# Start-up reordering: constant loads moved to ACT's DMA queue, first quantise and transpose moved ahead of weight preparation, first key stores and loads shared between SP and ACT

A Trainium2 kernel in raw Bass, reviewed for correctness before it was run.

## The reference

~~~python
import numpy as np
import jax
import jax.numpy as jnp
def _softmax(x, axis=-1):
    return jax.nn.softmax(x, axis=axis)
def _gelu(x):
    return jax.nn.gelu(x, approximate=True)
def _silu(x):
    return jax.nn.silu(x)
def _sigmoid(x):
    return jax.nn.sigmoid(x)
def _layernorm(x, axis=-1, eps=1e-05):
    m = jnp.mean(x, axis=axis, keepdims=True)
    v = jnp.var(x, axis=axis, keepdims=True)
    return (x - m) / jnp.sqrt(v + eps)
def _scatter_add(tgt, idx, src, axis=0):
    return tgt.at[idx].add(src)
def _segment_sum(src, seg, n):
    return jax.ops.segment_sum(src, seg, n)
kernel_name = 'mk_seq_postln_d1_jaxref_r4_6ea376'
def setup_inputs(seed: int=0):
    np.random.seed(seed)
    _w = jnp.asarray
    def _L0_attn_setup():
        import jax, jax.numpy as jnp
        import numpy as np
        import math
        H = 16
        def quant4(x):
            xs = jax.lax.stop_gradient(x)
            ma = jnp.maximum(jnp.max(jnp.abs(xs), axis=-1, keepdims=True), 1e-06)
            q = jnp.clip(jnp.round(xs / ma * 7.0), -8.0, 7.0)
            return x + jax.lax.stop_gradient(q * ma / 7.0 - xs)
        def ternary_weight(w):
            thresh = jax.lax.stop_gradient(0.05 * jnp.mean(jnp.abs(w)))
            sign = jnp.where(jnp.abs(w) < thresh, 0.0, jnp.sign(w))
            alpha = jnp.mean(jnp.abs(w), axis=1, keepdims=True)
            return sign * alpha + (w - jax.lax.stop_gradient(w))
        def rotary(t, n):
            half = t.shape[-1] // 2
            inv = 1.0 / 10000.0 ** (jnp.arange(half, dtype=t.dtype) / half)
            ang = jnp.arange(n, dtype=t.dtype)[:, None] * inv
            c, s = (jnp.cos(ang), jnp.sin(ang))
            t1, t2 = (t[..., ::2], t[..., 1::2])
            return jnp.concatenate([t1 * c - t2 * s, t1 * s + t2 * c], axis=-1)
        key = jax.random.key(seed)
        k1, k2, k3, k4 = jax.random.split(key, 4)
        B, N, d, r = (2, 512, 256, 32)
        dk = d // H
        x = jax.random.normal(k1, (B, N, d), dtype=jnp.float32)
        Wqkv_w = jax.random.normal(k2, (d, d), dtype=jnp.float32) / math.sqrt(d)
        Wqkv_b = jnp.zeros((d,), dtype=jnp.float32)
        U = jax.random.normal(k3, (dk, r), dtype=jnp.float32) / math.sqrt(dk)
        Wo_w = jax.random.normal(k4, (d, d), dtype=jnp.float32) / math.sqrt(d)
        return {'x': x, 'Wqkv_w': Wqkv_w, 'Wqkv_b': Wqkv_b, 'U': U, 'Wo_w': Wo_w}
    _L0_attn_in = _L0_attn_setup()
    def _L0_ffn_setup():
        import jax, jax.numpy as jnp
        import numpy as np
        D_IN, D_HID = (256, 1024)
        def _ternary(key, shape):
            return jax.random.randint(key, shape, -1, 2).astype(jnp.float32)
        def _tlin(x, w, s):
            return jnp.einsum('bsi,oi->bso', x, w) * s
        key = jax.random.key(seed)
        ks = jax.random.split(key, 12)
        inv = lambda fan: 1.0 / np.sqrt(fan).astype(np.float32)
        return {'x': jax.random.normal(ks[0], (4, 512, D_IN), dtype=jnp.float32), 'w1_w': _ternary(ks[1], (D_HID, D_IN)), 'w1_s': jax.random.uniform(ks[2], (D_HID,), dtype=jnp.float32) * inv(D_IN), 'w2_w': _ternary(ks[3], (D_HID, D_IN)), 'w2_s': jax.random.uniform(ks[4], (D_HID,), dtype=jnp.float32) * inv(D_IN), 'h1_w': _ternary(ks[5], (D_HID, D_HID)), 'h1_s': jax.random.uniform(ks[6], (D_HID,), dtype=jnp.float32) * inv(D_HID), 'h2_w': _ternary(ks[7], (D_HID, D_HID)), 'h2_s': jax.random.uniform(ks[8], (D_HID,), dtype=jnp.float32) * inv(D_HID), 'w3_w': _ternary(ks[9], (D_IN, D_HID)), 'w3_s': jax.random.uniform(ks[10], (D_IN,), dtype=jnp.float32) * inv(D_HID)}
    _L0_ffn_in = _L0_ffn_setup()
    _d = {'L0_attn_x': _L0_attn_in['x'], 'L0_attn_Wqkv_w': _L0_attn_in['Wqkv_w'], 'L0_attn_Wqkv_b': _L0_attn_in['Wqkv_b'], 'L0_attn_U': _L0_attn_in['U'], 'L0_attn_Wo_w': _L0_attn_in['Wo_w'], 'L0_ffn_w1_w': _L0_ffn_in['w1_w'], 'L0_ffn_w1_s': _L0_ffn_in['w1_s'], 'L0_ffn_w2_w': _L0_ffn_in['w2_w'], 'L0_ffn_w2_s': _L0_ffn_in['w2_s'], 'L0_ffn_h1_w': _L0_ffn_in['h1_w'], 'L0_ffn_h1_s': _L0_ffn_in['h1_s'], 'L0_ffn_h2_w': _L0_ffn_in['h2_w'], 'L0_ffn_h2_s': _L0_ffn_in['h2_s'], 'L0_ffn_w3_w': _L0_ffn_in['w3_w'], 'L0_ffn_w3_s': _L0_ffn_in['w3_s']}
    _x0 = _d['L0_attn_x']
    _d['L0_attn_x'] = jax.random.normal(jax.random.fold_in(jax.random.key(seed), 1), (1, 4096, 256), dtype=_x0.dtype)
    del _x0
    return _d
def reference(L0_attn_x, L0_attn_Wqkv_w, L0_attn_Wqkv_b, L0_attn_U, L0_attn_Wo_w, L0_ffn_w1_w, L0_ffn_w1_s, L0_ffn_w2_w, L0_ffn_w2_s, L0_ffn_h1_w, L0_ffn_h1_s, L0_ffn_h2_w, L0_ffn_h2_s, L0_ffn_w3_w, L0_ffn_w3_s):
    def _L0_attn_ref(x, Wqkv_w, Wqkv_b, U, Wo_w):
        import jax, jax.numpy as jnp
        import numpy as np
        import math
        H = 16
        def quant4(x):
            xs = jax.lax.stop_gradient(x)
            ma = jnp.maximum(jnp.max(jnp.abs(xs), axis=-1, keepdims=True), 1e-06)
            q = jnp.clip(jnp.round(xs / ma * 7.0), -8.0, 7.0)
            return x + jax.lax.stop_gradient(q * ma / 7.0 - xs)
        def ternary_weight(w):
            thresh = jax.lax.stop_gradient(0.05 * jnp.mean(jnp.abs(w)))
            sign = jnp.where(jnp.abs(w) < thresh, 0.0, jnp.sign(w))
            alpha = jnp.mean(jnp.abs(w), axis=1, keepdims=True)
            return sign * alpha + (w - jax.lax.stop_gradient(w))
        def rotary(t, n):
            half = t.shape[-1] // 2
            inv = 1.0 / 10000.0 ** (jnp.arange(half, dtype=t.dtype) / half)
            ang = jnp.arange(n, dtype=t.dtype)[:, None] * inv
            c, s = (jnp.cos(ang), jnp.sin(ang))
            t1, t2 = (t[..., ::2], t[..., 1::2])
            return jnp.concatenate([t1 * c - t2 * s, t1 * s + t2 * c], axis=-1)
        B, N, d = x.shape
        h = H
        dk = d // h
        proj = quant4(x) @ ternary_weight(Wqkv_w).T + Wqkv_b
        q = proj.reshape(B, N, h, dk).transpose(0, 2, 1, 3)
        k = proj.reshape(B, h, N, dk)
        v = proj.reshape(B, h, N, dk)
        q, k = (rotary(q, N), rotary(k, N))
        ql, kl = (q @ U, k @ U)
        att = jnp.einsum('bhnr,bhmr->bhnm', ql, kl) / math.sqrt(dk)
        y = jax.nn.softmax(att, axis=-1) @ v
        y = y.transpose(0, 2, 1, 3).reshape(B, N, d)
        return quant4(y) @ ternary_weight(Wo_w).T
    def _L0_ffn_ref(x, w1_w, w1_s, w2_w, w2_s, h1_w, h1_s, h2_w, h2_s, w3_w, w3_s):
        import jax, jax.numpy as jnp
        import numpy as np
        D_IN, D_HID = (256, 1024)
        def _ternary(key, shape):
            return jax.random.randint(key, shape, -1, 2).astype(jnp.float32)
        def _tlin(x, w, s):
            return jnp.einsum('bsi,oi->bso', x, w) * s
        h = jax.nn.silu(_tlin(x, w1_w, w1_s)) * _tlin(x, w2_w, w2_s)
        h = jax.nn.gelu(_tlin(h, h1_w, h1_s), approximate=False)
        h = jax.nn.gelu(_tlin(h, h2_w, h2_s), approximate=False)
        return _tlin(h, w3_w, w3_s)
    x = L0_attn_x
    x = _layernorm(x + _L0_attn_ref(x, L0_attn_Wqkv_w, L0_attn_Wqkv_b, L0_attn_U, L0_attn_Wo_w), axis=-1)
    x = _layernorm(x + _L0_ffn_ref(x, L0_ffn_w1_w, L0_ffn_w1_s, L0_ffn_w2_w, L0_ffn_w2_s, L0_ffn_h1_w, L0_ffn_h1_s, L0_ffn_h2_w, L0_ffn_h2_s, L0_ffn_w3_w, L0_ffn_w3_s), axis=-1)
    return x
_drawn_inputs = setup_inputs
def setup_inputs(seed=0):
    import zlib
    import numpy as np
    out = dict(_drawn_inputs(seed))
    spreads = {'L0_attn_Wqkv_b': (0.0, 0.1)}
    factors = {'L0_ffn_w1_w': 8.0,
     'L0_ffn_w1_s': 8.0,
     'L0_ffn_w2_w': 8.0,
     'L0_ffn_w2_s': 8.0,
     'L0_ffn_h1_w': 8.0,
     'L0_ffn_h1_s': 8.0,
     'L0_ffn_h2_w': 8.0,
     'L0_ffn_h2_s': 8.0,
     'L0_ffn_w3_w': 8.0,
     'L0_ffn_w3_s': 8.0}
    for name, (base, spread) in spreads.items():
        noise = np.random.default_rng([zlib.crc32(name.encode()), seed]).standard_normal(out[name].shape)
        drawn = base * np.exp(spread * noise) if base else spread * noise
        out[name] = jnp.asarray(drawn.astype(out[name].dtype))
    for name, factor in factors.items():
        out[name] = (out[name] * factor).astype(out[name].dtype)
    return out
~~~

## The kernel before

This version passed the check below.

Parts that the change does not touch are left out, as marked.

~~~python
from contextlib import ExitStack
import numpy as np
import concourse.bass as bass
from concourse import mybir
F32, F32R, BF16, I32 = mybir.dt.float32, mybir.dt.float32r, mybir.dt.bfloat16, mybir.dt.int32
ALU = mybir.AluOpType
ACT = mybir.ActivationFunctionType
AX = mybir.AxisListType
P = 128
N, D, H = 4096, 256, 16
DK = D // H
HALF = DK // 2
NT = N // P
QW = 512
NQ = N // QW
TQ = QW // P
HT = NT // H
KT = N // P
DC = D // P
HID = 1024
HC = HID // P
VW = 32
BL = 4
NBLK = H // BL
KQ = 8
KEYS = KQ * P
QPB = KT // KQ
PAIRS = 2 * KT
NB_ALL = NQ * NBLK
SLOTS = 3
RING = 6
ROUND = 1.5 * 2.0 ** 23
EPS = 1e-5
YS = 2
XB, FB = 3, 4
WCHUNKS = (2 * DC * HID + 2 * HC * HID + HC * D) // QW
SUM_LOW, SUM_HIGH = 1e-26, 1e37
SHIFT = 0.04
WPIECES = [2 * DC * HID // QW, HC * HID // QW, HC * HID // QW, HC * D // QW]
XT, PR, KT_, KG, KN, KM, QT_, QN = "XT", "PR", "KT", "KG", "KN", "KM", "QT", "QN"
BEFORE = [(XT, 0, 0), (PR, 0, 0), (PR, 1, 0), (KT_, 0, 0), (KT_, 1, 0), (XT, 0, 1), (KG, 0, 0), (KG, 1, 0),
          (QT_, 0, 0), (QT_, 1, 0), (PR, 0, 1), (PR, 1, 1), (KN, 0, 0), (QN, 0, 0), (KT_, 0, 1), (KT_, 1, 1),
          (KG, 0, 1), (KG, 1, 1), (KN, 0, 1), (KM, 0, 1), (XT, 0, 2), (PR, 0, 2), (PR, 1, 2)]
SETUP_AT = {}
# ... lines 45 to 55 left out
AFTER = {(PR, 1, 0): [("keys", 0), ("quantise", 1), ("queries", 0)], (QN, 0, 0): [("quantise", 2)], (KM, 0, NQ - 1): [("queries", 1)]}
# ... lines 57 to 62 left out
USE = {_v: _k for _k, _v in enumerate(BEFORE + [SETUP_AT[_u] for _u in sorted(SETUP_AT)])}
assert len(USE) == len(BEFORE) + len(SETUP_AT)
SETUP_UNITS = max(SETUP_AT) + 4
KEYS_AT, CONSTS_AT = {1: 24, 2: 56, 3: 88}, {1: 27, 2: 59, 3: 91}
class Steps:
    def __init__(self, eng, sem, base=0):
        self.eng, self.sem, self.base, self.n = eng, sem, base, 0
    def did(self, ins):
        ins.then_inc(self.sem, 1)
        self.n += 1
    def settle(self):
        self.eng.wait_ge(self.sem, self.base + self.n)
def postln_block(nc, a, out):
    ctx = ExitStack()
    with ctx:
        def sb(name, shape, dt):
            return ctx.enter_context(nc.sbuf_tensor(name, shape, dt))
        def sem(name):
            return ctx.enter_context(nc.semaphore(name))
        KSD = nc.dram_tensor("KSD", (H, 2 * DK + 1, N), F32).ap()
        QSD = nc.dram_tensor("QSD", (H, 2 * DK + 2, N), F32).ap()
        ident = sb("ident", [P, P], F32)
        identb = sb("identb", [P, P], BF16)
        sgn = sb("sgn", [P, 2, DC, D], BF16)
        alpha = sb("alpha", [P, 2, D], F32)
        s3 = sb("s3", [P, D], F32)
        s12 = sb("s12", [P, 4, HC], F32)
        mx = sb("mx", [P, 2, 3, TQ], F32)
        ma = sb("ma", [P, 3, TQ], F32)
# ... lines 92 to 100 left out
        def scope(*shapes):
            with ExitStack() as life:
                return [life.enter_context(nc.sbuf_tensor(*shape)) for shape in shapes]
        def weight_tiles(life, exact):
            dt, tag = (F32R, "r") if exact else (F32, "f")
            return [life.enter_context(nc.sbuf_tensor(name + tag, shape, dt)) for name, shape in (
# ... lines 107 to 133 left out
        with ExitStack() as life:
            mlp[False] = mlp_memory(False, weight_tiles(life, False))
        (TD, TP, xg, xq, qb, rq, rk, rkT, sqq, sqk, qhl, khl, sqr, kcr, rotq, rotk, bias, UTt, gblk, ones, nbk,
         kmp) = scope(
            ("TD", [P, 4 * QW], F32), ("TP", [P, 4 * QW], F32),
            ("xg", [P, 2, TQ, D], F32), ("xq", [P, TQ, D], F32), ("qb", [P, TQ, D], BF16),
            ("rq", [P, TQ, H, DK], F32), ("rk", [P, TQ, H, DK], F32), ("rkT", [P, 2, QW], F32),
            ("sqq", [P, 2, QW], F32R), ("sqk", [P, 2, QW], F32R),
            ("qhl", [P, 2, 2, QW], F32R), ("khl", [P, 2, 2, QW], F32R),
            ("sqr", [H, QW], F32R), ("kcr", [H, KEYS], F32R),
            ("rotq", [P, 2, NT, HALF], F32), ("rotk", [P, 2, HT * H * HALF], F32), ("bias", [P, D], F32),
            ("UTt", [2 * DK, P], F32), ("gblk", [P, P], F32), ("ones", [P, KEYS], F32),
            ("nbk", [P, 2, H], F32R), ("kmp", [H, 4 * H], F32))
        PS = ctx.enter_context(nc.psum_tensor("PS", [P, 8, QW], F32))
        ACC, MISC = PS[:, 6, :], PS[:, 7, :]
        MISCB = MISC.bitcast(BF16).rearrange("p (a b) -> p a b", b=P)
        W = TD[:, 0:1024].rearrange("p (w c d) -> p w c d", w=2, d=D)
        WA = TD[:, 1024:2048].rearrange("p (w c d) -> p w c d", w=2, d=D)
        WB = TP[:, 0:1024].rearrange("p (w c d) -> p w c d", w=2, d=D)
        WSG = TP[:, 1024:1536].bitcast(BF16).rearrange("p (w c d) -> p w c d", w=2, d=D)
        wc = [yq[:, :, :].rearrange("p i d -> p (i d)")[:, k * QW:(k + 1) * QW] for k in range(2)]
        wc16 = [qTb[:, 4 * k:4 * k + 4, :].rearrange("p a b -> p (a b)") for k in range(2)]
        consts_in, weights_in, x_in = sem("consts_in"), sem("weights_in"), [sem(f"x_in{k}") for k in range(2)]
        dve_set, pe_set = sem("dve_set"), sem("pe_set")
        dve_p, dve_c = sem("dve_p"), sem("dve_c")
        x_used, q_ready, proj_saved, qT_saved = sem("x_used"), sem("q_ready"), sem("proj_saved"), sem("qT_saved")
        rq_ready, rk_ready, rk_saved = sem("rq_ready"), sem("rk_ready"), sem("rk_saved")
        setup_full, setup_read = sem("setup_full"), sem("setup_read")
        q_high, k_high, q_abs, k_abs = sem("q_high"), sem("k_high"), sem("q_abs"), sem("k_abs")
        consts_ready, dve_s = sem("consts_ready"), sem("dve_s")
        q_out, k_out = [sem(f"q_out{g}") for g in range(NQ)], [sem(f"k_out{g}") for g in range(NQ)]
        qn_out, consts_out = [sem(f"qn_out{g}") for g in range(NQ)], [sem(f"consts_out{b}") for b in range(NBLK)]
        attended = sem("attended")
        y_back, x_back = sem("y_back"), sem("x_back")
        w_in = {e: [sem(f"w_in{k}_{e}") for k in range(4)] for e in (True, False)}
        w_count = {True: [16 * n for n in WPIECES], False: [16] * 4}
        wc_in, pool_step, weights_checked = [sem(f"wc_in{k}") for k in range(2)], sem("pool_step"), sem("weights_checked")
        stored = sem("stored")
        def attempt(tag, rows):
# ... lines 173 to 177 left out
            return at
        def wait_alone(eng, *waits):
            waits = [(sem, value if isinstance(value, int) else eng.to_reg(value)) for sem, value in waits]
            eng.wait_ge(consts_in, 16)
            for sem, value in waits:
                eng.wait_ge(sem, value)
        first, again = attempt("first", 3 * DK + 1), attempt("again", 3 * DK + 2)
        sums_checked, sums_T, flag_ready = sem("sums_checked"), sem("sums_T"), sem("flag_ready")
        m_in, m_done = sem("m_in"), sem("m_done")
# ... lines 187 to 197 left out
        silu_saved, x1_split, dve_f = sem("silu_saved"), sem("x1_split"), sem("dve_f")
        oproj_bank = PS[:, 5:7, :].rearrange("p a (b d) -> p (a b) d", d=D)
        x1T_bank = PS[:, 5:7, :].rearrange("p a (b t) -> p (a b) t", t=P)
        out_bank = PS[:, 4:4 + TQ, 0:D]
        def maxima(v, s, m):
            s.did(v.tensor_scalar(m[:, 0, :], m[:, 0, :], 1e-6, None, ALU.max))
# ... lines 204 to 208 left out
        K_DVE_F = {True: 50, False: 25}
        def keys_in(at, n0, q):
            b, k = divmod(q, QPB)
            if at is first:
                return b * 160 + (96 if k < 2 else 160)
            return n0 * (QPB * 32) + (q // 2 + 1) * 64
# ... lines 215 to 273 left out
        y_rows = a["y"].rearrange("(n r) (q c) -> n (r q) c", n=NB_ALL, c=H * DK)
        def load_keys(sp, at, q):
            hb, k = divmod(q % (NBLK * QPB), QPB)
            ks = KSD.rearrange("(s e) r k -> e r s k", e=2)
            for e in range(2):
                for r0, r1, to in ((0, 2 * DK, 0), (DK, 2 * DK, 2 * DK)):
                    sp.dma_start(KSL[64 * e + to:64 * e + to + r1 - r0, q % 2, :, :].bitcast(F32),
                                 ks[e, r0:r1, 2 * hb:2 * hb + 2, k * KEYS:(k + 1) * KEYS]).then_inc(at["k_in"][q % 2], 16)
        def load_consts(sp, at, q):
            hb = q // QPB % NBLK
            ks = KSD.rearrange("(s e) r k -> e r s k", e=2)
# ... lines 285 to 318 left out
        BANKS = (7, 0, 1, 2, 3, 4, 5)
        bank_number = {use: BANKS[use % len(BANKS)] if use < len(BEFORE) else 7 for use in USE.values()}
        bank_before = {use: max([k for k in range(use) if bank_number[k] == bank_number[use]], default=-1)
                       for use in USE.values()}
        def setup_pe(pe, what, i, g):
            use = USE[what, i, g]
            bank = PS[:, bank_number[use], :]
# ... lines 326 to 357 left out
        def setup_act(act, what, i, g):
            use = USE[what, i, g]
            bank = PS[:, bank_number[use], :]
            if use < len(BEFORE) and what in (XT, KT_, KG, QT_):
# ... lines 362 to 366 left out
                elif what == KT_:
                    if g:
                        act.wait_ge(setup_full, USE[KG, i, g - 1] + 1)
                    act.copy(rkT[:, i, :], bank).then_inc(rk_saved, 1)
                else:
# ... lines 372 to 375 left out
            if what == KG and i == 1:
                act.wait_ge(k_high, 2 * g + 2)
                if g:
                    act.wait_ge(setup_full, USE[KN, 0, g - 1] + 1)
                act.activation(sqk[:, :, :], khl[:, 0, :, :].bitcast(F32), ACT.Abs).then_inc(k_abs, 1)
            if what == QT_ and i == 1:
                act.wait_ge(q_high, 2 * g + 2)
                if g:
                    act.wait_ge(setup_full, USE[QN, 0, g - 1] + 1)
                act.activation(sqq[:, :, :], qhl[:, 0, :, :].bitcast(F32), ACT.Abs).then_inc(q_abs, 1)
        def quantise(v, s, g):
            m = mx[:, g % 2, :, :]
            src = xg[:, g % 2, :, :]
            v.wait_ge(x_in[g % 2], 16 * (g // 2) + 16)
            s.did(v.tensor_reduce(m[:, 0, :], src, AX.X, ALU.max, apply_absolute_value=True))
            s.settle()
# ... lines 392 to 432 left out
        def setup_dve(v, s, what, i, g):
            use = USE[what, i, g]
            bank = PS[:, bank_number[use], :]
            before = use < len(BEFORE)
            if what == XT:
                if before:
# ... lines 439 to 447 left out
            elif what == PR:
# ... lines 449 to 454 left out
                if i == 1:
                    v.wait_ge(setup_read, use + 1)
                    v.tensor_tensor(V17[:, g * TQ:(g + 1) * TQ, :, 0:DK], xq[:, :, :].rearrange("p i (c f) -> p i c f", f=DK),
                                    bias[:, :].rearrange("p (c f) -> p c f", f=DK).unsqueeze(1).to_broadcast([P, TQ, H, DK]),
                                    ALU.add).then_inc(proj_saved, 1)
                    v.wait_ge(proj_saved, g + 1)
            elif what == KT_:
# ... lines 462 to 464 left out
                else:
# ... lines 466 to 468 left out
                    v.nop().then_inc(setup_read, 1)
            elif what in (KG, QT_):
                hl, high, out, count = (khl, k_high, k_out, 128) if what == KG else (qhl, q_high, q_out, 64)
                v.wait_ge(setup_full, use + 1)
                if i == 0 and g:
                    v.wait_ge(out[g - 1], count)
                    v.wait_ge(k_abs if what == KG else q_abs, g)
                if not before:
                    v.tensor_copy(hl[:, 0, i, :], bank).then_inc(high, 1)
# ... lines 478 to 484 left out
            elif what == KN:
                v.wait_ge(setup_full, use + 1)
                v.tensor_reduce(kmp[:, 2 * g:2 * g + 2], bank[0:H, :].rearrange("p (u k) -> p u k", u=2), AX.X,
                                ALU.max).then_inc(setup_read, 1)
            elif what == KM:
                v.wait_ge(setup_full, use + 1)
                v.tensor_reduce(kmp[:, H:H + 1], bank[0:H, 0:H], AX.X, ALU.max).then_inc(setup_read, 1)
                v.wait_ge(setup_read, use + 1)
                if g > 1:
                    v.wait_ge(consts_out[g // 2 - 1], 16)
                v.tensor_scalar(kcr[:, :], ones[0:H, :], kmp[:, H:H + 1], -SHIFT, ALU.mult, ALU.mult).then_inc(consts_ready, 1)
            for task, n in AFTER.get((what, i, g), []):
                if task == "quantise":
                    quantise(v, s, n)
                elif task == "keys":
                    rotate_keys(v, s, n)
                else:
                    rotate_queries(v, s, n)
        def store_setup(sp, what, i, g):
            if what == XT and g + 1 < NQ and g:
                sp.wait_ge(x_used, g)
                load_x(sp, g + 1)
            if what == KG and i == 1:
                sp.wait_ge(setup_read, USE[KG, 1, g] + 1)
                for p in range(2):
                    for half in range(2):
                        for u in range(2):
                            sp.dma_start(KSD[2 * g + u, (1 - p) * DK:(2 - p) * DK, half * (N // 2):(half + 1) * (N // 2)].rearrange(
                                "f (c k) -> c f k", c=8), khl[:, p, half, u * 256:(u + 1) * 256].bitcast(F32)).then_inc(k_out[g], 16)
            if what == QT_ and i == 1:
                sp.wait_ge(setup_read, USE[QT_, 1, g] + 1)
                for p in range(2):
                    for half in range(2):
                        sp.dma_start(QSD[8 * half:8 * half + 8, p * DK:(p + 1) * DK, g * QW:(g + 1) * QW],
                                     qhl[:, p, half, :].bitcast(F32)).then_inc(q_out[g], 16)
            if what == QN:
                sp.wait_ge(setup_read, USE[QN, 0, g] + 1)
                sp.dma_start(QSD[:, 2 * DK:2 * DK + 1, g * QW:(g + 1) * QW].rearrange("h a k -> (h a) k"),
                             sqr[:, :].bitcast(F32)).then_inc(qn_out[g], 16)
            if what == KM:
                b = g // 2
                sp.wait_ge(consts_ready, b + 1)
                sp.dma_start(KSD[BL * b:BL * b + BL, 2 * DK:2 * DK + 1, 0:KEYS].rearrange("h a k -> (h a) k"),
                             kcr[BL * b:BL * b + BL, :].bitcast(F32)).then_inc(consts_out[b], 16)
        x_rows = a["x"].rearrange("(t p) d -> p t d", p=P)
        def load_x(sp, g):
            sp.dma_start(xg[:, g % 2, :, :], x_rows[:, g * TQ:(g + 1) * TQ, :]).then_inc(x_in[g % 2], 16)
        def first_pe(pe, at):
            units = NB_ALL * KT
            pe.wait_ge(setup_read, len(BEFORE))
            for pair in range(SLOTS):
                scores_pe(pe, at, 0, pair)
            for unit in range(units):
# ... lines 538 to 541 left out
                if unit in SETUP_AT:
                    setup_pe(pe, *SETUP_AT[unit])
                if unit % KT == 0:
                    pe.wait_ge(at["acc_saved"], unit // KT + 1)
                sums_pe(pe, at, unit, unit // KT % NBLK)
        def first_act(act, at):
            for pair in range(2 * NB_ALL * KT):
# ... lines 549 to 551 left out
                slot = 2 * (pair % SLOTS)
                act.activation(PB[:, pair % RING, :], PS[:, slot:slot + 2, :].rearrange("p a b -> p (a b)"),
                               ACT.Exp).then_inc(at["probs_ready"], 1)
                if pair % 2 and (pair - 5) // 2 in SETUP_AT:
# ... lines 556 to 564 left out
        def block_dve(v, at, b):
            sums = accS[:, :].rearrange("p (b f) -> p b f", f=VW)
            s = Steps(v, at["dve_step"], 2 * b)
            v.wait_ge(at["probs_free"], b * KT + KT)
            if b > 0:
# ... lines 570 to 579 left out
        def first_sp(sp, at):
            for unit in range(NB_ALL * KT):
# ... lines 582 to 590 left out
                for b in KEYS_AT:
                    if unit == KEYS_AT[b]:
                        sp.wait_ge(at["scores_ready"], (QPB * b - 1) * 2 * KQ)
                        for g in (2 * b, 2 * b + 1):
                            sp.wait_ge(k_out[g], 128)
                        load_keys(sp, at, QPB * b)
                    if unit == CONSTS_AT[b]:
                        sp.wait_ge(consts_out[b], 16)
                        load_consts(sp, at, QPB * b)
                    if unit == CONSTS_AT[b] + 6:
# ... lines 601 to 630 left out
        def maxima_pe(pe):
# ... lines 632 to 634 left out
            with pe.Fori(0, H) as h:
# ... lines 636 to 644 left out
                pe.wait_ge(negmax_ready, h + 1)
                pe.transpose(PS[0:NT, 0, 0:P], negmax, ident[:, :]).then_inc(negmaxT_ready, 1)
                pe.nop().then_inc(m_done, 1)
        def maxima_dve(v):
            v.nop().then_inc(mrow_ready, 1)
            v.nop().then_inc(mrow_out, 1)
            with v.Fori(0, H) as h:
# ... lines 652 to 659 left out
                v.wait_ge(mrow_out, h * 32 + 1)
                v.tensor_copy(mrow[0:NT, 0, :], PS[0:NT, 0, 0:P]).then_inc(mrow_high, 1)
                v.wait_ge(mrow_high, h + 1)
                v.tensor_tensor(mrow[0:NT, 1, :], PS[0:NT, 0, 0:P], mrow[0:NT, 0, :].bitcast(F32),
                                ALU.subtract).then_inc(mrow_ready, 1)
                v.wait_ge(mrow_ready, h + 2)
        def sums_left_range(eng):
            eng.wait_ge(flag_ready, 1)
            return eng.value_load(flag[0:1, 0:1], min_val=0, max_val=1) == 1
        def feed(eng, program):
            eng.wait_ge(flag_ready, 1)
            inexact = eng.value_load(flag[0:1, 1:2], min_val=0, max_val=1)
            with eng.If(inexact == 0):
# ... lines 673 to 683 left out
        def feed_pool(pool, exact):
            if not exact:
# ... lines 686 to 689 left out
                for w, dst, at, n in ((0, w12[:, :, :, :].rearrange("p w c n -> p (w c n)"), 0, n12),
                                      (1, wh[0][:, :, :].rearrange("p c n -> p (c n)"), n12, nh),
                                      (2, wh[1][:, :, :].rearrange("p c n -> p (c n)"), n12 + nh, nh),
                                      (3, w3[:, :, :].rearrange("p c n -> p (c n)"), n12 + 2 * nh, HC * D)):
                    pool.dma_start(dst, a["mlp"][:, at:at + n]).then_inc(w_in[exact][w], 16)
            for k in range(4):
                pool.wait_ge(w_in[exact][k], w_count[exact][k])
        def feed_sp(sp, exact):
# ... lines 698 to 702 left out
            def load_y(g):
                for s in range(4):
                    sp.dma_start(yb[s * VW:(s + 1) * VW, :].rearrange("p (h f) -> p h f", h=H),
                                 y_v[g, s]).then_inc(y_back, 16)
            def load_x(g):
                k = g % XB * TQ
                for s in range(4):
# ... lines 710 to 729 left out
        def feed_pe(pe, exact):
            _, _, qb2, _, _, w12, wh, w3, hidden, x1p = mlp[exact]
            NP = 2 if exact else 1
# ... lines 733 to 781 left out
            def layer4(g):
# ... lines 783 to 789 left out
                ins.then_inc(l_ready[3], 1)
            def body(g, more, first):
                def next_y():
                    if not first:
# ... lines 794 to 814 left out
        def feed_act(act, exact):
            _, _, _, SL, hf, _, _, _, hidden, x1p = mlp[exact]
            x1_whole = SL[:, :, :] if exact else x1p[:, 0, :, :]
            def sqrt(call, slots):
                act.wait_ge(var_ready, call)
                act.activation(rs[:, 0, slots[0]:slots[-1] + 1, :], mv[:, slots[0]:slots[-1] + 1, :, 1], ACT.Sqrt,
                               bias=epsc[:, :]).then_inc(std_ready, 1)
            def part_o(g):
                act.wait_ge(yT_ready, g + 1)
                act.copy(qTb[:, :, :], MISCB[:, 0:8, :]).then_inc(yT_saved, 1)
            def part_x1(g):
                act.wait_ge(x1T_ready, g + 1)
                act.copy(x1_whole.rearrange("p c n -> p (c n)"),
                         x1T_bank.rearrange("p a t -> p (a t)")).then_inc(x1T_saved, 1)
            def body(g, more, first):
                for o in range(HC):
                    act.wait_ge(l_ready[0], g * HC + o + 1)
                    if o >= 2:
                        act.wait_ge((l_read if exact else l_saved)[0], g * HC + o - 1)
                    act.activation(SL[:, o % 2, :], PS[:, 2 * (o % 2), :], ACT.Silu,
                                   scale=s12[:, 0, o:o + 1]).then_inc(silu_saved, 1)
                for l in (1, 2):
                    for o in range(HC):
# ... lines 838 to 840 left out
                        act.activation(hf[:, o % FB, :] if exact else hidden[l % 2][:, 0, o, :], PS[:, o % 4, :], ACT.Gelu,
                                       scale=s12[:, 1 + l, o:o + 1]).then_inc((l_read if exact else l_saved)[l], 1)
                        if more and (l, o) == (1, 4):
                            part_o(g + 1)
# ... lines 845 to 856 left out
        def feed_dve(v, exact):
# ... lines 858 to 880 left out
            def norms(sf, call, x1_of, out_of):
# ... lines 882 to 906 left out
                sf.settle()
                for k, src, ready in todo:
                    for i in range(TQ):
                        ins = v.tensor_scalar(src[:, i, :], src[:, i, :], mv[:, k, i, 0:1], rs[:, 1, k, i:i + 1],
                                              ALU.subtract, ALU.mult)
                    ins.then_inc(ready, 1)
# ... lines 913 to 915 left out
            def gate(sf, g):
                for o in range(HC):
                    v.wait_ge(silu_saved, g * HC + o + 1)
                    v.scalar_tensor_tensor(hf[:, o % FB, :] if exact else hidden[0][:, 0, o, :], PS[:, 2 * (o % 2) + 1, :], s12[:, 1, o:o + 1],
                                           SL[:, o % 2, :], ALU.mult, ALU.mult).then_inc((l_read if exact else l_saved)[0], 1)
                    if exact:
                        v.wait_ge(l_read[0], g * HC + o + 1)
                        split(sf, hf[:, o % FB, :], [hidden[0][:, r, o, :] for r in range(2)], l_saved[0])
            def residual(sf, g):
                xg = xb[:, bass.ds(g % XB * TQ, TQ), :]
                v.wait_ge(l_ready[3], g + 1)
                v.tensor_tensor(yq[:, :, :], out_bank, s3[:, :].unsqueeze(1).to_broadcast([P, TQ, D]),
                                ALU.mult).then_inc(l_saved[3], 1)
                v.wait_ge(l_saved[3], g + 1)
                sf.did(v.tensor_tensor(xg, yq[:, :, :], xg, ALU.add))
            def body(g, more, first, base):
                sf = Steps(v, dve_f, base)
                gate(sf, g)
                if more:
                    v.wait_ge(x1T_saved, g + 1)
                    part_y(sf, g + 1)
                if exact:
                    split_hidden(sf, g, 1)
                norms(sf, g + 2, g + 1 if more else None, None if first else g - 1)
                if exact:
                    split_hidden(sf, g, 2)
# ... lines 942 to 947 left out
                return sf.n
            sf = Steps(v, dve_f)
            part_y(sf, 0)
            norms(sf, 1, 0, None)
            if exact:
                split_x1(sf, 0)
            n = sf.n
            n += body(0, True, True, n)
            K = K_DVE_F[exact]
            with v.Fori(1, NQ - 1) as g:
                k = body(g, True, False, (g - 1) * K + n)
                assert k == K, k
            n += (NQ - 2) * K
            n += body(NQ - 1, False, False, n)
            norms(Steps(v, dve_f, n), NQ + 2, None, NQ - 1)
        @block.sync
        def _(sp):
            for dst, src in ((ident[:, :], a["ident"]), (gblk[:, :], a["mask"]), (UTt[:, :], a["UT"]),
                             (rotq[:, :, :, :], a["rotq"]), (rotk[:, :, :], a["rotk"]), (bias[:, :], a["bias"]),
                             (s3[:, :], a["s3"]), (s12[:, :, :], a["s12"])):
                sp.dma_start(dst, src).then_inc(consts_in, 16)
            for k, w in enumerate(("Wqkv", "Wo")):
                sp.dma_start(W[:, k, :, :], a[w].rearrange("(c p) d -> p c d", p=P)).then_inc(weights_in, 16)
            load_x(sp, 0)
            load_x(sp, 1)
            for v in BEFORE:
                store_setup(sp, *v)
                if v == (KM, 0, 1):
                    for g in range(2):
                        sp.wait_ge(k_out[g], 128)
                    for q in range(2):
                        load_keys(sp, first, q)
                    sp.wait_ge(q_out[0], 64)
                    sp.wait_ge(qn_out[0], 16)
                    load_queries(sp, first, 0, 0)
                    sp.wait_ge(consts_out[0], 16)
                    for q in range(2):
                        load_consts(sp, first, q)
            first_sp(sp, first)
            with sp.If(sums_left_range(sp)):
                for k in range(2):
                    sp.wait_ge(first["y_out"][k], 16 * (NB_ALL // 2))
                maxima_sp(sp)
                sp.wait_ge(again["dve_step"], 2)
                with sp.Fori(0, NQ) as j:
                    attend_sp(sp, again, j * NBLK, j, NBLK, 1)
                for k in range(2):
                    sp.wait_ge(again["y_out"][k], 16 * (NB_ALL // 2) + 1)
            for k in range(2):
                sp.wait_ge(first["y_out"][k], 16 * (NB_ALL // 2))
            sp.wait_ge(attended, 1)
            feed(sp, feed_sp)
        @block.gpsimd
        def _(pool):
            pool.memset(same[:, :], 1.0).then_inc(pool_step, 1)
            pool.wait_ge(setup_read, len(USE))
            pool.wait_ge(q_out[NQ - 1], 64)
            pool.wait_ge(k_out[NQ - 1], 128)
            pool.wait_ge(qn_out[NQ - 1], 16)
            pool.wait_ge(consts_out[NBLK - 1], 16)
            for n in range(2):
                pool.dma_start(wc[n], a["mlp"][:, n * QW:(n + 1) * QW]).then_inc(wc_in[n], 16)
# ... lines 1010 to 1015 left out
                pool.tensor_copy(wc16[k], wc[k]).then_inc(pool_step, 1)
                pool.wait_ge(pool_step, step + 1)
                pool.tensor_tensor(wc[k], wc[k], wc16[k], ALU.subtract).then_inc(pool_step, 1)
                pool.wait_ge(pool_step, step + 2)
                pool.tensor_scalar(wc[k], wc[k], 0.0, None, ALU.is_equal).then_inc(pool_step, 1)
                pool.wait_ge(pool_step, step + 3)
                pool.tensor_tensor(same[:, :], same[:, :], wc[k], ALU.mult).then_inc(pool_step, 1)
                pool.wait_ge(pool_step, step + 4)
                if n + 2 < WCHUNKS:
                    pool.dma_start(wc[k], a["mlp"][:, (n + 2) * QW:(n + 3) * QW]).then_inc(wc_in[k], 16)
            pool.nop().then_inc(weights_checked, 1)
            pool.wait_ge(attended, 1)
            feed(pool, feed_pool)
        @block.tensor
        def _(pe):
            pe.wait_ge(consts_in, 16 * 8)
            pe.wait_ge(dve_set, 3)
            ins = pe.matmul(PS[:, 0, 0:2 * DC], ones[:, 0:P], sm[:, 0, 0:2 * DC], start=True, stop=True)
            ins.then_inc(pe_set, 1)
            pe.wait_ge(dve_set, 7)
            for k in range(2):
                for c in range(DC):
                    ins = pe.matmul(PS[:, 1 + k, c * P:(c + 1) * P], ones[:, 0:P], accS[:, (k * DC + c) * P:(k * DC + c + 1) * P],
                                    start=True, stop=True)
            ins.then_inc(pe_set, 1)
            pe.matmul(PS[:, 3, 0:P], UTt[:, :], UTt[:, :], start=True, stop=True).then_inc(pe_set, 1)
            pe.wait_ge(dve_set, 8)
            for k in range(2):
                for c in range(DC):
                    for r in range(DC):
                        ins = pe.transpose(MISCB[:, k * 4 + c * 2 + r, :], WSG[:, k, r, c * P:(c + 1) * P], identb[:, :])
            ins.then_inc(pe_set, 1)
            pe.wait_ge(dve_set, 13)
            for v in BEFORE:
                setup_pe(pe, *v)
            first_pe(pe, first)
            pe.wait_ge(sums_checked, 2)
            for k in range(2):
                ins = pe.transpose(MISC[0:1, k * P:(k + 1) * P], sm[:, 5, k:k + 1], ident[:, :])
            ins.then_inc(sums_T, 1)
            with pe.If(sums_left_range(pe)):
                maxima_pe(pe)
                pe.nop().then_inc(again["scores_ready"], 1)
                pe.nop().then_inc(again["probs_free"], 1)
                with pe.Fori(0, NQ) as j:
                    attend_pe(pe, again, j * NBLK, NBLK, 1)
            feed(pe, feed_pe)
        @block.scalar
        def _(act):
            for v in BEFORE:
                setup_act(act, *v)
            first_act(act, first)
            with act.If(sums_left_range(act)):
                act.nop().then_inc(again["probs_ready"], 1)
                with act.Fori(0, NQ) as j:
                    attend_act(act, again, j * NBLK, NBLK, 1)
            feed(act, feed_act)
        @block.vector
        def _(v):
            s = Steps(v, dve_p)
            v.wait_ge(consts_in, 16 * 8)
            v.tensor_copy(identb[:, :], ident[:, :]).then_inc(dve_set, 1)
            v.memset(ones[:, :], 1.0).then_inc(dve_set, 1)
            v.wait_ge(weights_in, 32)
            v.tensor_reduce(sm[:, 0, 0:2 * DC], W.rearrange("p w c d -> p (w c) d"), AX.X, ALU.add,
                            apply_absolute_value=True).then_inc(dve_set, 1)
            s.did(v.memset(epsc[:, :], EPS))
            s.did(v.memset(V17[:, :, :, DK:DK + 1], 1.0))
            s.did(v.memset(nbk[:, :, :].bitcast(F32), 0.0))
            s.did(v.memset(kmp[:, :], 0.0))
            v.wait_ge(dve_set, 3)
            s.did(v.tensor_scalar(sm[:, 1, 0:4], sm[:, 0, 0:4], 1.0 / D, None, ALU.mult))
            s.settle()
            for k in range(4):
                v.tensor_scalar(accS[:, k * P:(k + 1) * P], ident[:, :], sm[:, 1, k:k + 1], None, ALU.mult).then_inc(dve_set, 1)
            v.wait_ge(pe_set, 1)
            s.did(v.tensor_reduce(sm[:, 2, 0:2], PS[:, 0, 0:4].rearrange("p (w c) -> p w c", w=2), AX.X, ALU.add))
            s.settle()
            s.did(v.tensor_scalar(sm[:, 3, 0:2], sm[:, 2, 0:2], 0.05 / (D * D), None, ALU.mult))
            s.did(v.tensor_scalar(sm[:, 3, 2:4], sm[:, 2, 0:2], -0.05 / (D * D), None, ALU.mult))
            s.settle()
            for k in range(2):
                s.did(v.tensor_scalar(WA[:, k, :, :], W[:, k, :, :], sm[:, 3, k:k + 1], None, ALU.is_ge))
                s.did(v.tensor_scalar(WB[:, k, :, :], W[:, k, :, :], sm[:, 3, 2 + k:3 + k], None, ALU.is_le))
            s.settle()
            v.tensor_tensor(WSG, WA, WB, ALU.subtract).then_inc(dve_set, 1)
            for half in range(2):
                s.did(v.tensor_scalar(nbk[:, half, 8 * half:8 * half + 8], gblk[:, 0:P:DK], DK ** 0.5, None, ALU.mult))
            s.settle()
            v.wait_ge(pe_set, 4)
            v.tensor_copy(alpha[:, 0, :], PS[:, 1, 0:D]).then_inc(dve_set, 1)
            v.tensor_copy(alpha[:, 1, :], PS[:, 2, 0:D]).then_inc(dve_set, 1)
            v.tensor_tensor(gblk[:, :], PS[:, 3, 0:P], gblk[:, :], ALU.mult).then_inc(dve_set, 1)
            v.tensor_copy(sgn[:, :, :, :].rearrange("p w c d -> p (w c d)"),
                          MISCB[:, 0:8, :].rearrange("p a b -> p (a b)")).then_inc(dve_set, 1)
            v.memset(ACC, 0.0).then_inc(dve_set, 1)
            v.wait_ge(dve_set, 13)
            s = Steps(v, dve_s)
            quantise(v, s, 0)
            for k in BEFORE:
                setup_dve(v, s, *k)
            v.nop().then_inc(first["acc_saved"], 1)
            first_dve(v, s, first)
            s = Steps(v, dve_c)
            sums = LS[:, :, :].rearrange("p n h -> p (n h)")
            okay = accS[:, :]
            v.wait_ge(first["y_ready"], NB_ALL)
            s.did(v.tensor_scalar(okay, sums, SUM_LOW, None, ALU.is_ge))
            s.settle()
            s.did(v.scalar_tensor_tensor(okay, sums, SUM_HIGH, okay, ALU.is_le, ALU.mult))
            s.settle()
            v.tensor_reduce(sm[:, 5, 0:1], okay, AX.X, ALU.min).then_inc(sums_checked, 1)
            v.wait_ge(weights_checked, 1)
            v.tensor_reduce(sm[:, 5, 1:2], same[:, :], AX.X, ALU.min).then_inc(sums_checked, 1)
# ... lines 1130 to 1146 left out
def kernel(**inputs):
# ... lines 1148 to 1161 left out
    arrays = {
# ... lines 1163 to 1165 left out
        "UT": np.ascontiguousarray(np.tile(np.asarray(inputs["L0_attn_U"]).T, (1, P // DK))),
        "bias": np.ascontiguousarray(np.broadcast_to(np.asarray(inputs["L0_attn_Wqkv_b"]), (P, D))),
        "s3": np.ascontiguousarray(np.broadcast_to(np.asarray(inputs["L0_ffn_w3_s"]), (P, D))),
        "s12": np.ascontiguousarray(np.stack(
            [np.asarray(inputs[f"L0_ffn_{k}_s"]).reshape(HC, P).T for k in ("w1", "w2", "h1", "h2")], axis=1)),
        "mlp": np.ascontiguousarray(np.concatenate(
            [rows(inputs[f"L0_ffn_{k}_w"], n).reshape(P, -1)
             for k, n in (("w1", DC), ("w2", DC), ("h1", HC), ("h2", HC), ("w3", HC))], axis=1)),
        "ident": np.eye(P, dtype=f),
        "fold": np.tile(np.eye(VW, dtype=f), (P // VW, 1)),
        "mask": np.kron(np.eye(P // DK, dtype=f), np.full((DK, DK), DK ** -0.5, f)),
        "rotq": np.ascontiguousarray(rq.transpose(1, 0, 2, 3)),
        "rotk": np.ascontiguousarray(rk.transpose(1, 0, 2, 3, 4).reshape(P, 2, HT * H * HALF)),
    }
    nc = _bacc.Bacc("TRN2", target_bir_lowering=False, num_devices=1)
    args = {k: nc.dram_tensor(f"in_{k}", v.shape, mybir.dt.from_np(v.dtype), kind="ExternalInput").ap()
            for k, v in arrays.items()}
    args["y"] = nc.dram_tensor("y", (P, N // P * D), F32).ap()
    out = nc.dram_tensor("out", (N, D), F32, kind="ExternalOutput").ap()
# ... lines 1185 to 1188 left out
~~~

## The change

The change shortens the time before attention starts. Activations load first, ACT issues the constant loads, and a separate `tables_in` semaphore holds back only the work that needs rotation tables, bias and scales. The first quantise and its transpose run before the ternary-weight preparation, whose sign transposes move to bank 4 so that bank 7 can hold the activation transpose. ACT also stores the high half of key group 1 and loads the second key slot, so the two queues share the first key traffic.

~~~diff
--- before.py
+++ after.py
@@ -146,15 +146,16 @@
             ("nbk", [P, 2, H], F32R), ("kmp", [H, 4 * H], F32))
         PS = ctx.enter_context(nc.psum_tensor("PS", [P, 8, QW], F32))
         ACC, MISC = PS[:, 6, :], PS[:, 7, :]
         MISCB = MISC.bitcast(BF16).rearrange("p (a b) -> p a b", b=P)
+        SGNB = PS[:, 4, :].bitcast(BF16).rearrange("p (a b) -> p a b", b=P)
         W = TD[:, 0:1024].rearrange("p (w c d) -> p w c d", w=2, d=D)
         WA = TD[:, 1024:2048].rearrange("p (w c d) -> p w c d", w=2, d=D)
         WB = TP[:, 0:1024].rearrange("p (w c d) -> p w c d", w=2, d=D)
         WSG = TP[:, 1024:1536].bitcast(BF16).rearrange("p (w c d) -> p w c d", w=2, d=D)
         wc = [yq[:, :, :].rearrange("p i d -> p (i d)")[:, k * QW:(k + 1) * QW] for k in range(2)]
         wc16 = [qTb[:, 4 * k:4 * k + 4, :].rearrange("p a b -> p (a b)") for k in range(2)]
-        consts_in, weights_in, x_in = sem("consts_in"), sem("weights_in"), [sem(f"x_in{k}") for k in range(2)]
+        consts_in, tables_in, weights_in, x_in = sem("consts_in"), sem("tables_in"), sem("weights_in"), [sem(f"x_in{k}") for k in range(2)]
         dve_set, pe_set = sem("dve_set"), sem("pe_set")
         dve_p, dve_c = sem("dve_p"), sem("dve_c")
         x_used, q_ready, proj_saved, qT_saved = sem("x_used"), sem("q_ready"), sem("proj_saved"), sem("qT_saved")
         rq_ready, rk_ready, rk_saved = sem("rq_ready"), sem("rk_ready"), sem("rk_saved")
@@ -499,19 +500,21 @@
                 elif task == "keys":
                     rotate_keys(v, s, n)
                 else:
                     rotate_queries(v, s, n)
+        def store_keys(eng, g, p):
+            for half in range(2):
+                for u in range(2):
+                    eng.dma_start(KSD[2 * g + u, (1 - p) * DK:(2 - p) * DK, half * (N // 2):(half + 1) * (N // 2)].rearrange(
+                        "f (c k) -> c f k", c=8), khl[:, p, half, u * 256:(u + 1) * 256].bitcast(F32)).then_inc(k_out[g], 16)
         def store_setup(sp, what, i, g):
             if what == XT and g + 1 < NQ and g:
                 sp.wait_ge(x_used, g)
                 load_x(sp, g + 1)
             if what == KG and i == 1:
                 sp.wait_ge(setup_read, USE[KG, 1, g] + 1)
-                for p in range(2):
-                    for half in range(2):
-                        for u in range(2):
-                            sp.dma_start(KSD[2 * g + u, (1 - p) * DK:(2 - p) * DK, half * (N // 2):(half + 1) * (N // 2)].rearrange(
-                                "f (c k) -> c f k", c=8), khl[:, p, half, u * 256:(u + 1) * 256].bitcast(F32)).then_inc(k_out[g], 16)
+                for p in range(int(g == 1), 2):
+                    store_keys(sp, g, p)
             if what == QT_ and i == 1:
                 sp.wait_ge(setup_read, USE[QT_, 1, g] + 1)
                 for p in range(2):
                     for half in range(2):
@@ -961,29 +964,24 @@
             n += body(NQ - 1, False, False, n)
             norms(Steps(v, dve_f, n), NQ + 2, None, NQ - 1)
         @block.sync
         def _(sp):
-            for dst, src in ((ident[:, :], a["ident"]), (gblk[:, :], a["mask"]), (UTt[:, :], a["UT"]),
-                             (rotq[:, :, :, :], a["rotq"]), (rotk[:, :, :], a["rotk"]), (bias[:, :], a["bias"]),
-                             (s3[:, :], a["s3"]), (s12[:, :, :], a["s12"])):
-                sp.dma_start(dst, src).then_inc(consts_in, 16)
+            load_x(sp, 0)
             for k, w in enumerate(("Wqkv", "Wo")):
                 sp.dma_start(W[:, k, :, :], a[w].rearrange("(c p) d -> p c d", p=P)).then_inc(weights_in, 16)
-            load_x(sp, 0)
             load_x(sp, 1)
             for v in BEFORE:
                 store_setup(sp, *v)
-                if v == (KM, 0, 1):
-                    for g in range(2):
-                        sp.wait_ge(k_out[g], 128)
-                    for q in range(2):
-                        load_keys(sp, first, q)
+                if v == (KG, 1, 1):
                     sp.wait_ge(q_out[0], 64)
                     sp.wait_ge(qn_out[0], 16)
                     load_queries(sp, first, 0, 0)
+                    for g in range(2):
+                        sp.wait_ge(k_out[g], 128)
+                    load_keys(sp, first, 0)
+                if v == (KM, 0, 1):
                     sp.wait_ge(consts_out[0], 16)
-                    for q in range(2):
-                        load_consts(sp, first, q)
+                    load_consts(sp, first, 0)
             first_sp(sp, first)
             with sp.If(sums_left_range(sp)):
                 for k in range(2):
                     sp.wait_ge(first["y_out"][k], 16 * (NB_ALL // 2))
@@ -1027,9 +1025,11 @@
             pool.wait_ge(attended, 1)
             feed(pool, feed_pool)
         @block.tensor
         def _(pe):
-            pe.wait_ge(consts_in, 16 * 8)
+            pe.wait_ge(consts_in, 16 * 3)
+            pe.wait_ge(dve_set, 1)
+            setup_pe(pe, *BEFORE[0])
             pe.wait_ge(dve_set, 3)
             ins = pe.matmul(PS[:, 0, 0:2 * DC], ones[:, 0:P], sm[:, 0, 0:2 * DC], start=True, stop=True)
             ins.then_inc(pe_set, 1)
             pe.wait_ge(dve_set, 7)
@@ -1042,12 +1042,12 @@
             pe.wait_ge(dve_set, 8)
             for k in range(2):
                 for c in range(DC):
                     for r in range(DC):
-                        ins = pe.transpose(MISCB[:, k * 4 + c * 2 + r, :], WSG[:, k, r, c * P:(c + 1) * P], identb[:, :])
+                        ins = pe.transpose(SGNB[:, k * 4 + c * 2 + r, :], WSG[:, k, r, c * P:(c + 1) * P], identb[:, :])
             ins.then_inc(pe_set, 1)
             pe.wait_ge(dve_set, 13)
-            for v in BEFORE:
+            for v in BEFORE[1:]:
                 setup_pe(pe, *v)
             first_pe(pe, first)
             pe.wait_ge(sums_checked, 2)
             for k in range(2):
@@ -1061,10 +1061,22 @@
                     attend_pe(pe, again, j * NBLK, NBLK, 1)
             feed(pe, feed_pe)
         @block.scalar
         def _(act):
+            for dst, src in ((ident[:, :], a["ident"]), (gblk[:, :], a["mask"]), (UTt[:, :], a["UT"])):
+                act.dma_start(dst, src).then_inc(consts_in, 16)
+            for dst, src in ((bias[:, :], a["bias"]), (rotk[:, :, :], a["rotk"]), (rotq[:, :, :, :], a["rotq"]),
+                             (s3[:, :], a["s3"]), (s12[:, :, :], a["s12"])):
+                act.dma_start(dst, src).then_inc(tables_in, 16)
             for v in BEFORE:
                 setup_act(act, *v)
+                if v == (KG, 1, 1):
+                    store_keys(act, 1, 0)
+            for g in range(2):
+                act.wait_ge(k_out[g], 128)
+            load_keys(act, first, 1)
+            act.wait_ge(consts_out[0], 16)
+            load_consts(act, first, 1)
             first_act(act, first)
             with act.If(sums_left_range(act)):
                 act.nop().then_inc(again["probs_ready"], 1)
                 with act.Fori(0, NQ) as j:
@@ -1072,10 +1084,12 @@
             feed(act, feed_act)
         @block.vector
         def _(v):
             s = Steps(v, dve_p)
-            v.wait_ge(consts_in, 16 * 8)
+            v.wait_ge(consts_in, 16 * 3)
             v.tensor_copy(identb[:, :], ident[:, :]).then_inc(dve_set, 1)
+            at_first = Steps(v, dve_s)
+            quantise(v, at_first, 0)
             v.memset(ones[:, :], 1.0).then_inc(dve_set, 1)
             v.wait_ge(weights_in, 32)
             v.tensor_reduce(sm[:, 0, 0:2 * DC], W.rearrange("p w c d -> p (w c) d"), AX.X, ALU.add,
                             apply_absolute_value=True).then_inc(dve_set, 1)
@@ -1106,13 +1120,13 @@
             v.tensor_copy(alpha[:, 0, :], PS[:, 1, 0:D]).then_inc(dve_set, 1)
             v.tensor_copy(alpha[:, 1, :], PS[:, 2, 0:D]).then_inc(dve_set, 1)
             v.tensor_tensor(gblk[:, :], PS[:, 3, 0:P], gblk[:, :], ALU.mult).then_inc(dve_set, 1)
             v.tensor_copy(sgn[:, :, :, :].rearrange("p w c d -> p (w c d)"),
-                          MISCB[:, 0:8, :].rearrange("p a b -> p (a b)")).then_inc(dve_set, 1)
+                          SGNB[:, 0:8, :].rearrange("p a b -> p (a b)")).then_inc(dve_set, 1)
             v.memset(ACC, 0.0).then_inc(dve_set, 1)
             v.wait_ge(dve_set, 13)
-            s = Steps(v, dve_s)
-            quantise(v, s, 0)
+            v.wait_ge(tables_in, 16 * 5)
+            s = at_first
             for k in BEFORE:
                 setup_dve(v, s, *k)
             v.nop().then_inc(first["acc_saved"], 1)
             first_dve(v, s, first)
~~~

## The check

The check is the build for the chip, then a run in the instruction-level simulator with its race detector on. The run must end, and the outputs must be finite and agree with the reference within bounds. The ways it can end:

A. it passes
B. a data race: two accesses to the same memory (SBUF, PSUM or DRAM) that nothing orders, a PSUM bank conflict among them
C. a semaphore race: a wait that different increments can meet, or an increment or clear that is not ordered with a wait and can change what the wait sees
D. deadlock or hang: instructions wait on each other for ever, whether the build finds the cycle, the simulator stops, or the run times out
E. NaN or inf turns up in an output or on the way
F. wrong values: finite, but they differ from the reference by more than the check allows
G. a read of memory that was never written or still holds another tile's data, or an access out of bounds
H. the build refuses the kernel: no space, an operand or instruction that the hardware rules do not allow, or a check of the builder such as low-precision accumulation
I. the chip stops the program with an error

## The review, before the run

**Constants.** `consts_in` now counts three DMAs (ident, mask, UT). PE and DVE both wait for `16 * 3`, which is the full total. `tables_in` counts five, and DVE waits for `16 * 5` before `s = at_first`, so `bias`, `rotq` and `rotk` are covered for every `setup_dve`. ACT reads `s12` only in `feed_act`, after `flag_ready`, which follows DVE's wait. `wait_alone` still asks for `consts_in` 16, which 48 satisfies. The visible code has no other wait above 48.

**dve_set / pe_set.** The increments are identb 1, ones 2, reduce 3, accS 4–7, WSG 8, alpha 9–10, gblk 11, sgn 12, ACC 13. `quantise` adds to `dve_s` and `q_ready`, not to `dve_set`. `setup_pe` for XT signals `setup_full`, so `pe_set` still reaches 4 at the sign transposes.

**PSUM.** `BANKS[0]` is 7, so XT(0,0) occupies bank 7 while the weights are prepared. The old sign transposes into `MISCB` would have overwritten it; `SGNB` is bank 4. Bank 4 is next written by use 5, (XT,0,1), after PE's `wait_ge(dve_set, 13)`, hence after the sgn copy. Banks 0–3 are protected by the same wait. Bank 7 is next used by use 7, whose `bank_before` is 0. The Trainium skill's PSUM page says a 2-byte transpose overwrites rather than accumulates, so bank 4 needs no clearing.

**Early quantise.** DVE needs only `x_in[0]` ≥ 16, and `load_x(sp, 0)` is now SP's first instruction. PE waits for `dve_set` 1 (identb) before its transpose. DVE waits for nothing from PE until after `quantise`, so there is no cycle. `at_first` is the same `Steps` object that becomes `s`, so the `dve_s` count continues correctly.

**Key stores.** For g = 1, SP stores p = 1 (4 DMAs) and ACT stores p = 0 (4 DMAs). Together they make 8 × 16 = 128, the value every `k_out` waiter uses. For other g, `range(int(g == 1), 2)` still gives both halves. ACT issues its store after `act.wait_ge(k_high, 2 * g + 2)`, which is 4 at g = 1, so both high halves are written. The next overwrite of `khl` at g = 2 waits for `k_out[1]` ≥ 128, which includes ACT's DMAs.

**Key loads.** `load_keys(act, first, 1)` gives 64. By `keys_in`, PE waits for 96 before using q = 1, so constants must supply the other 32. SP does the same for slot 0. ACT waits for both `k_out` at 128 and for `consts_out[0]`. SP's later reload of slot 1 (q = 3) should follow `scores_ready` ≥ 32, which PE reaches only after `k_in[1]` ≥ 96. ACT's increments are then ordered before SP's. The skill's DMA page warns about two in-flight DMAs sharing a semaphore; here each wait takes the complete total.

**Deadlock.** At (KG,1,1) SP waits for queries stored earlier in its own program and for ACT's store. ACT needs nothing later from SP to reach that store. ACT then waits for `consts_out[0]`, stored by SP at (KM,0,1) after DVE's `consts_ready`. DVE needs no ACT work beyond `BEFORE` for that.

**Numerics and shapes.** The arithmetic is unchanged. `SGNB` has the same [P, 8, 128] bf16 shape as `MISCB`.

**Least trust.** The omitted body of `quantise` matters most. `W` is a view of `TD[:, 0:1024]`, and its DMA is now in flight during the first quantise. If `quantise` used `TD` as scratch, it would race with that load. The visible buffers in `quantise` are `xg` and `mx`. `TD` and `TP` are four 512-column pieces each, which fits the rotations, so `TD` is unlikely there. The second risk is the omitted reload waits in `first_sp`.

Chances: A 76%, B 9%, C 4%, D 4%, E 1%, F 3%, G 1%, H 1%, I 1%.
Forecast: A

## The result

The version passed the check. It also gave the right result on a Trainium2 chip.

## Which parts matter

Each of these was run through the same check:

- the change without its part at lines 1046 to 1067 (from `ins = pe.transpose(MISCB[:, k * 4 + c * 2 + r, :], WSG[:, k, r, c * P:`) of the kernel before: deadlocked ("DeadlockException: Deadlock detected! / simulate(): machine quiescent with 20 timeline(s) still parked — deadlock: /   core 0 I-16374: parked on SemWait { wait: SyncWait { sync_type: semaphore, id: 116, ant_name: Some("setup_full"), wait_mode: sem_ge_imm, wait_value: Some(1), wait_reg: None }, receive_overhead_ns: 8 }")
- the change without its part at lines 1076 to 1114 (from `v.wait_ge(consts_in, 16 * 8)`) of the kernel before: deadlocked ("DeadlockException: Deadlock detected! / simulate(): machine quiescent with 20 timeline(s) still parked — deadlock: /   core 0 I-16373: parked on SemWait { wait: SyncWait { sync_type: semaphore, id: 116, ant_name: Some("setup_full"), wait_mode: sem_ge_imm, wait_value: Some(1), wait_reg: None }, receive_overhead_ns: 8 }")

## Why

The change holds because the moved work keeps complete semaphore totals, its own PSUM bank and a continuous step count.

**Constant loads.** ACT issues three DMAs on `consts_in` and five on `tables_in`. PE and DVE wait for `16 * 3`; DVE waits for `16 * 5` before its `BEFORE` loop, the first place the rotation tables and bias can be read. The separate semaphore matters. If all eight DMAs had stayed on `consts_in` with a wait of 48, any mix of them could have met it, as the Trainium skill's DMA page warns for DMAs sharing a semaphore (not run).

The two runs with a part left out show this coupling.
- Without lines 1046 to 1067, ACT issues no constant loads, and SP's loads are already gone. PE and DVE both stop at their first wait, `consts_in` for 48, which nothing increments.
- Without lines 1076 to 1114, DVE stops at its first wait, `v.wait_ge(consts_in, 16 * 8)`, while only 48 arrive. PE passes its own wait and stops at `pe.wait_ge(dve_set, 1)`, before `setup_pe(pe, *BEFORE[0])`.

Either way the first transpose never runs, and the message shows a wait on `setup_full` for 1 still parked. That waiter is most likely ACT at `BEFORE[0]`; its lines are left out.

**Banks 7 and 4.** The first activation transpose is use 0 and `BANKS[0]` is 7. It may still be there when the sign transposes run, so these go to bank 4 through `SGNB`. Use 5, the next writer of bank 4, comes after PE's `pe.wait_ge(dve_set, 13)`, which follows the `sgn` copy. Left in `MISCB`, the sign transposes would have overwritten bank 7 with nothing in the printed code ordering them after its reader (not run alone). `BEFORE[1:]` keeps `setup_full` from being counted twice.

**Step count.** `quantise(v, at_first, 0)` advances `dve_s`, and `s = at_first` carries that count on. A fresh `Steps(v, dve_s)` would restart at zero, so every later `settle` on it would wait for a count too low by the number of steps already taken, and could pass early (not run alone).

**Key stores.** For g = 1, SP stores p = 1 and ACT stores p = 0, four DMAs each, so `k_out[1]` reaches 8 × 16 = 128. ACT's DMAs follow `act.wait_ge(k_high, 2 * g + 2)` in its own program, so program order alone is not relied on. Without `int(g == 1)`, SP would store the high half too: the total becomes 192, and a wait for 128 can be met early (not run).

**Key loads.** ACT loads slot 1, SP slot 0. Each slot gets 64 from `load_keys`; the 96 in `keys_in` leaves 32 for `load_consts`.

**Order between SP and ACT.** SP, after storing at (KG,1,1), waits for `k_out[1]`, whose other half ACT stores after its own (KG,1,1). ACT needs nothing that SP issues after that point to get there. ACT's later wait for `consts_out[0]` is met by SP's store at (KM,0,1). No cycle forms.

**Not settled.** Both partial runs stop at start-up, so they say nothing about `SGNB`, `at_first` or the key split separately. The full run, with the race detector on, covers these together.

## On a chip

The result states that this version also gave the right result on a Trainium2 chip. No timing is shown, so whether start-up became shorter is open. How DMA completions on the SP and ACT queues interleave in other runs is also open, but the complete totals on `consts_in`, `tables_in` and `k_out[1]` do not depend on their order; that rests on the code and the skill's DMA page.

## The review in hindsight

The forecast of a pass was right. The deciding work was counting each new total against its waits: three DMAs for `consts_in`, five for `tables_in`, and four plus four for `k_out[1]`. Placing `BANKS[0]` at bank 7 and use 5 at bank 4 then closed the PSUM question.

The partial runs agree with the first of those counts: each takes away one side of the constant-load change and ends in a deadlock at start-up.

The place given the least trust was the hidden body of `quantise`, which now runs while `W`, a view of `TD`, may still be loading. The passing run with the race detector on reported no such race. The other open point, the reload waits hidden in `first_sp`, was likewise covered by the full run.

The review explained why `at_first` keeps the `dve_s` count but did not say what a fresh `Steps` object would have done. That is an omission in explanation and not an error.

## What to carry to other kernels

When loads move to another queue and their semaphore is split, change the issuer and every wait together: both runs that kept only one side of the constant-load change deadlocked at start-up. Where early work needs only some of the loads, give those their own semaphore and wait for its complete total, because the skill's DMA page shows that in-flight DMAs sharing one semaphore can meet a partial count early. When one engine's share of a store goes to another, recount the total that every waiter uses. When work is hoisted, check which PSUM bank it now occupies and who else writes that bank in the meantime.
